# A change to a kernel

A Trainium2 kernel in Tile for eight cores. Each change is traced through the code before it is run; then its result is given, and at the end why.

## The inputs

From the reference program:

~~~python
kernel_name = 'mk_conv_preact_d2_conv_nhwc96_ab3936'
~~~

The reference program's inputs, by name, type and shape, before any split over the cores:

~~~text
x: bfloat16 [16, 64, 64, 96]
L0_conv_W1: bfloat16 [384, 96]
L0_conv_b1: bfloat16 [384]
L0_conv_W2: bfloat16 [96, 384]
L0_conv_b2: bfloat16 [96]
L0_conv_coef: bfloat16 [384, 3]
L1_conv_W_in: bfloat16 [384, 96]
L1_conv_conv_w: bfloat16 [192, 3]
L1_conv_conv_b: bfloat16 [192]
L1_conv_W_x: bfloat16 [38, 192]
L1_conv_W_dt: bfloat16 [192, 6]
L1_conv_b_dt: bfloat16 [192]
L1_conv_A_log: bfloat16 [192, 16]
L1_conv_D: bfloat16 [192]
L1_conv_W_out: bfloat16 [96, 192]
~~~

## The kernel

This version passes the check below. Lines that stand in the diff are not repeated here, as marked.

~~~python
import numpy as np
import concourse.bass as bass
import concourse.tile as tile
from concourse import mybir
BF = mybir.dt.bfloat16
F32 = mybir.dt.float32
AF = mybir.ActivationFunctionType
OP = mybir.AluOpType
H = W = 64
C = 96
L = H * W
HID = 384
NH, NW = 97, 98
NWH = NW // 2
DI, NS, DTR = 192, 16, 6
KP = 512
NCH = L // (2 * KP)
WCOL = L // 2 + 4
def input_shard_spec():
    return {"x": (("core_a", "core_b", "hbm"), None, None, None)}
def _up(n):
    k = np.arange(-32, 33)
    a = 2 * np.pi * (np.arange(n)[:, None] / n - np.arange(64)[None, :] / 64)
    return np.cos(a[:, :, None] * k).sum(-1) / 64
def _down(n):
    k = np.arange(-32, 33)
    r = np.where(np.abs(k) == 32, 0.5, 1.0)
    a = 2 * np.pi * (np.arange(64)[:, None] / 64 - np.arange(n)[None, :] / n)
    return (np.cos(a[:, :, None] * k) * r).sum(-1) / n
def _tables():
    cols, parts = {}, []
    def put(name, a):
        t = np.zeros((128, a.shape[1]), np.float32)
        t[: a.shape[0]] = a
        cols[name] = (sum(p.shape[1] for p in parts), a.shape[1])
        parts.append(t)
    p = np.arange(128)
    put("ident", np.eye(128))
    put("uw", _up(NW).T)
    uh = _up(NH).T
    put("uh0", np.concatenate([uh, 0 * uh]))
# ... lines 42 to 48 stand in the diff
    nc = tc.nc
    V, S, G, PE, SP = nc.vector, nc.scalar, nc.gpsimd, nc.tensor, nc.sync
    tab, cols = _tables()
    tabd = nc.inline_tensor(tab)
    gm = np.kron(np.eye(32), np.full((3, 3), 1.0 / 3)).astype(np.float32)
    gmd = nc.inline_tensor(gm)
    from contextlib import ExitStack
    with ExitStack() as es:
        const = es.enter_context(tc.sbuf_pool(name="const", bufs=1))
        big = es.enter_context(tc.sbuf_pool(name="big", bufs=1))
        wk = es.enter_context(tc.sbuf_pool(name="wk", bufs=2))
        ps = es.enter_context(tc.psum_pool(name="ps", bufs=1))
        dram = es.enter_context(tc.tile_pool(name="dram", bufs=1, space=bass.MemoryType.DRAM))
        nbuf = {"A": 2, "B": 2, "Y": 2, "M": 2}
        def bank(tag, name="bk"):
            return ps.tile([128, 512], F32, name=name + tag, tag=tag, bufs=nbuf[tag])
        class Cyc:
            def __init__(self, tags):
                self.tags, self.i = tags, 0
# ... lines 68 to 79 stand in the diff
        gmt = const.tile([C, C], F32, name="gmt")
        SP.dma_start(out=gmt[:], in_=gmd[:, :])
        def T(name):
            o, n = cols[name]
            return tb[:, o : o + n]
        ident = T("ident")
        raw = big.tile([128, 2, WCOL], BF, name="raw", tag="dl1_1")
        rawf = raw[:].rearrange("p a b -> p (a b)")
        used = [0]
        def ld(parts, dims, src, eng=None, p0=0):
            n = int(np.prod(dims))
            v = rawf[p0 : p0 + parts, used[0] : used[0] + n]
            used[0] += n
            if len(dims) > 1:
                v = v.rearrange("p (a b) -> p a b", b=dims[-1])
            (eng or SP).dma_start(out=v, in_=src)
            return v
        coef = ld(128, [3, 3], ins["L0_conv_coef"].rearrange("(t p) c -> p t c", p=128), S)
        W1 = ld(128, [3, C], ins["L0_conv_W1"].rearrange("(t p) c -> p t c", p=128), S)
        W2 = ld(C, [HID], ins["L0_conv_W2"][:, :], S)
        b1c = ld(128, [3], ins["L0_conv_b1"].rearrange("(t p) -> p t", p=128), S)
        b1r = const.tile([C + 1, HID], BF, name="b1r")
        S.dma_start(out=b1r[C : C + 1, :], in_=ins["L0_conv_b1"][None, :])
        b2c = ld(C, [1], ins["L0_conv_b2"][:, None], S)
        Win = ld(96, [4, C], ins["L1_conv_W_in"].rearrange("(t p) c -> p t c", p=96))
        cw = ld(96, [2, 3], ins["L1_conv_conv_w"].rearrange("(t p) c -> p t c", p=96))
        Wx = ld(38, [DI], ins["L1_conv_W_x"][:, :])
        Wdt = ld(96, [2, DTR], ins["L1_conv_W_dt"].rearrange("(t p) c -> p t c", p=96))
        Wout = ld(C, [DI], ins["L1_conv_W_out"][:, :])
        def ldvec(name, src, n):
            t = const.tile([128, 2, n], BF, name=name + "b")
            SP.dma_start(out=t[:, 0, :], in_=src[0:128])
            SP.dma_start(out=t[0:64, 1, :], in_=src[128:192])
            SP.dma_start(out=t[64:128, 1, :], in_=src[128:192])
            f = const.tile([128, 2, n], F32, name=name)
            V.tensor_copy(f[:], t[:])
            return f
        convb = ldvec("convb", ins["L1_conv_conv_b"][:, None], 1)
        bdt = ldvec("bdt", ins["L1_conv_b_dt"][:, None], 1)
        Dv = ldvec("Dv", ins["L1_conv_D"][:, None], 1)
        Al = ldvec("Al", ins["L1_conv_A_log"], NS)
        cyc = Cyc(["M", "A", "M", "A", "A", "B"])
        def tr(out, in_, n_in, scale=None):
            t = cyc()
            f = in_.shape[-1]
            PE.matmul(t[0:f, 0:n_in], in_, ident[0:n_in, 0:n_in], start=True, stop=True)
            V.tensor_copy(out, t[0:f, 0:n_in])
        coff = const.tile([128, 3, 3], F32, name="coff")
        V.tensor_copy(coff[:], coef[:])
        b1f = const.tile([128, 3], F32, name="b1f")
        V.tensor_copy(b1f[:], b1c[:])
        b2f = const.tile([C, 1], F32, name="b2f")
        V.tensor_copy(b2f[:], b2c[:])
        w1T = const.tile([C, HID], BF, name="w1T")
        w2T = const.tile([128, 3, C], BF, name="w2T")
        w2c1 = const.tile([128, 3, C], BF, name="w2c1")
        w2c2 = const.tile([128, 3, C], BF, name="w2c2")
        for t in range(3):
            tr(w1T[:, t * 128 : (t + 1) * 128], W1[:, t, :], 128)
            tr(w2T[:, t, :], W2[:, t * 128 : (t + 1) * 128], C)
            V.tensor_scalar(w2c1[:, t, :], w2T[:, t, :], coff[:, t, 1:2], None, OP.mult)
            V.tensor_scalar(w2c2[:, t, :], w2T[:, t, :], coff[:, t, 2:3], None, OP.mult)
        v0 = const.tile([128, 3], BF, name="v0")
        v0f = const.tile([128, 3], F32, name="v0f")
        V.tensor_tensor(v0f[:], coff[:, :, 1], b1f[:], OP.mult)
        V.tensor_tensor(v0[:], v0f[:], coff[:, :, 0], OP.add)
        pm = cyc()
        for t in range(3):
            PE.matmul(pm[0:C, 0:C], W1[:, t, :], w2c1[:, t, :], start=(t == 0), stop=(t == 2))
        Mt = const.tile([C, C], BF, name="Mt")
        V.tensor_copy(Mt[:], pm[0:C, 0:C])
        pm = cyc()
        for t in range(3):
# ... lines 153 to 158 stand in the diff
        WzT = const.tile([C, DI], BF, name="WzT")
        for t in range(2):
            for k in range(3):
                wsc = wk.tile([96, C], BF, name="wsc")
                V.tensor_scalar(wsc[:], Win[:, t, :], cwf[:, t, k : k + 1], None, OP.mult)
                tr(WcT[:, k, t * 96 : (t + 1) * 96], wsc[:], 96)
            tr(WzT[:, t * 96 : (t + 1) * 96], Win[:, 2 + t, :], 96)
        WdtT = const.tile([DTR, DI], BF, name="WdtT")
        for t in range(2):
            tr(WdtT[:, t * 96 : (t + 1) * 96], Wdt[:, t, :], 96)
        def both(out, lhs_of, rhs):
            n = rhs.shape[-1]
            t = cyc()
            PE.matmul(t[:, 0:n], lhs_of(0, 128), rhs, start=True, stop=True)
            V.tensor_copy(out[:, 0, :], t[:, 0:n])
            t = cyc()
            PE.matmul(t[0:64, 0:n], lhs_of(128, 192), rhs, start=True, stop=True)
            PE.matmul(t[64:128, 0:n], lhs_of(128, 192), rhs, start=True, stop=True)
            V.tensor_copy(out[:, 1, :], t[:, 0:n])
        Wd = const.tile([128, 2, DI], BF, name="Wd")
        both(Wd, lambda a, b: Wx[0:DTR, a:b], WdtT[:, :])
        def phases(src, n, name):
            t = const.tile([128, 2, n], BF, name=name)
            V.memset(t[:], 0.0)
            for ph in range(2):
                r = slice(64 * ph, 64 * ph + 64)
                V.tensor_copy(t[r, ph, :], src[r, 1, :])
            return t
        WdP = phases(Wd, DI, "WdP")
        WxT = const.tile([128, 2, 38], BF, name="WxT")
        both(WxT, lambda a, b: Wx[:, a:b], ident[0:38, 0:38])
        WoT = const.tile([128, 2, C], BF, name="WoT")
        both(WoT, lambda a, b: Wout[:, a:b], ident[0:C, 0:C])
        WoP = phases(WoT, C, "WoP")
        WB = const.tile([128, 2, 128], BF, name="WB")
        WC = const.tile([128, 2, 128], BF, name="WC")
        for i, (dst, o) in enumerate(((WB, DTR), (WC, DTR + NS))):
            for h in range(2):
                V.tensor_copy(dst[:, h, :].rearrange("p (a n) -> p a n", n=NS), WxT[:, h, None, o : o + NS].to_broadcast([128, 8, NS]))
        WBP, WCP = phases(WB, 128, "WBP"), phases(WC, 128, "WCP")
        Ae = const.tile([128, 2, NS], F32, name="Ae")
        S.activation(Ae[:], Al[:], AF.Exp)
        Aneg = const.tile([128, 2, NS], BF, name="Aneg")
        V.tensor_scalar(Aneg[:], Ae[:], -1.0, None, OP.mult)
        selA = const.tile([128, 2, 128, NS], BF, name="selA")
        for h in range(2):
# ... lines 205 to 345 stand in the diff
                return (c * KP + 1) if ph == 0 else (c * KP + 2)
# ... lines 347 to 408 stand in the diff
                    t = bank("M")
                    PE.matmul(t[:, :], Wt[:, 0, :], a1["xc"][:, ph, sl], start=True, stop=False)
# ... lines 411 to 426 stand in the diff
                S.copy(Bt[:, 1, :], bc(WB, WBP, 1, sh)[:, :])
                S.copy(Ct[:, 0, :], bc(WC, WCP, 0, sh)[:, :])
                S.copy(Ct[:, 1, :], bc(WC, WCP, 1, sh)[:, :])
                cb = wk.tile([128, KP], BF, name="cb", bufs=1)
                V.tensor_tensor(cb[:], Ct[:, 0, :], bc(WB, WBP, 0, sh)[:, :], OP.mult)
                if c == NCH - 1:
# ... lines 433 to 444 stand in the diff
                    if part == 0:
                        pY = [bank("Y"), bank("Y")]
                        PE.matmul(pY[0][:, :], dD[:, 0, :], a1["xc"][:, 0, sh], start=True, stop=False, skip_group_check=True)
# ... lines 448 to 453 stand in the diff
                    for g in range(16 if part == 0 else 8):
                        for _once in range(1):
                            gg = g if part == 0 else 16 + g
                            if part == 0:
                                lE = lO = selA[:, 0, 8 * g : 8 * g + 8].rearrange("p d n -> p (d n)")
                                lS, mS = lE, dp1
                                mE, mO = a1["dl"][:, 0, sh], a1["dl"][:, 1, sh]
                                uE = u1[8 * g : 8 * g + 8, 0, :]
                                uO = u1[8 * g : 8 * g + 8, 1, :]
                                yE, yO, iE, iO = pY[0], pY[1], g, g
                            else:
                                lE = selA[:, 1, 8 * g : 8 * g + 8].rearrange("p d n -> p (d n)")
                                lO = selA[:, 1, 64 + 8 * g : 72 + 8 * g].rearrange("p d n -> p (d n)")
                                lS, mS = selP[:, 8 * g : 8 * g + 8].rearrange("p d n -> p (d n)"), dp2
                                mE = mO = a2["dl"][:, sh]
                                uE, uO = u2[8 * g : 8 * g + 8, :], u2[64 + 8 * g : 72 + 8 * g, :]
                                yE, yO, iE, iO = pY[0], pY[0], g, 8 + g
                            ub = wk.tile([128, 2, KP], BF, name="ub", bufs=3)
                            SP.dma_start(out=ub[:, 0, :], in_=uE[:, None, uul].to_broadcast([8, 16, KP]))
                            SP.dma_start(out=ub[:, 1, :], in_=uO[:, None, usl].to_broadcast([8, 16, KP]))
                            tE = bank("A")
                            PE.matmul(tE[:, :], lE, mE, start=True, stop=True)
                            aE = wk.tile([128, KP], BF, name="aE")
                            S.activation(aE[:], tE[:, :], AF.Exp)
                            tO = bank("A")
                            PE.matmul(tO[:, :], lO, mO, start=True, stop=True)
                            aO = wk.tile([128, KP], BF, name="aO")
                            S.activation(aO[:], tO[:, :], AF.Exp)
                            tS = bank("A")
                            PE.matmul(tS[:, :], lS, mS[:], start=True, stop=True)
                            aS = wk.tile([128, KP], F32, name="aS")
                            S.activation(aS[:], tS[:, :], AF.Exp)
                            bb = wk.tile([128, 2, KP], BF, name="bb")
                            V.tensor_tensor(bb[:], ub[:], Bt[:], OP.mult)
                            m = wk.tile([128, KP], BF, name="m")
                            V.tensor_tensor(m[:], aO[:], bb[:, 0, :], OP.mult)
                            pB = bank("B")
                            PE.matmul(pB[:, :], ident, bb[:, 1, :], start=True, stop=False)
                            PE.matmul(pB[:, :], ident, m[:], start=False, stop=True)
                            hh = wk.tile([128, KP], BF, name="hh")
                            V.tensor_tensor_scan(hh[:], aS[:], pB[:, :], 0.0 if c == 0 else hc[:, gg : gg + 1], OP.mult, OP.add)
                            if c < NCH - 1:
                                G.tensor_copy(hc[:, gg : gg + 1], hh[:, KP - 1 : KP])
                            ca = wk.tile([128, KP], BF, name="ca")
                            G.tensor_tensor(ca[:], Ct[:, 0, :], aE[:], OP.mult)
                            q1 = wk.tile([128, KP], BF, name="q1")
                            G.tensor_tensor(q1[:], Ct[:, 1, :], hh[:], OP.mult)
# ... lines 501 to 508 stand in the diff
                            V.tensor_tensor(yg1[:, ph, :], pY[ph][:, :], a1["z"][:, ph, sh], OP.mult)
                    else:
                        V.tensor_tensor(yg2[:], pY[0][:, :], a2["z"][:, sh], OP.mult)
                ob = wk.tile([128, 8, C], BF, name="ob")
                obv = ob[:].rearrange("p (q two) c -> p q two c", two=2)
                for ph in (1, 0):
                    t = bank("M")
                    for q in range(4):
                        o = t[:, q * C : (q + 1) * C]
                        x0 = 2 * k0 + 2 + 2 * q - ph
                        PE.matmul(o, yg1[:, ph, q::4], WoT[:, 0, :], start=True, stop=False)
                        PE.matmul(o, yg2[:, q::4], WoP[:, ph, :], start=False, stop=False)
                        PE.matmul(o, x1[:, x0 : x0 + 1017 : 8], ident[0:C, 0:C], start=False, stop=True)
                    S.copy(obv[:, :, 1 - ph, :], t[:, 0 : 4 * C].rearrange("p (q c) -> p q c", c=C))
# ... lines 523 to 558 stand in the diff
~~~

## The check

Each version is built for the chip and then run in the instruction-level simulator with its race detector on. The run must end, and the outputs must be finite and agree with the reference within bounds. A version can fail by a data race, a semaphore race, a deadlock, NaN or inf, wrong values, a read of memory that it has not written, or a refusal by the build. The simulator fills memory that was never written with NaN and refuses most reads of bytes that still belong to an earlier tile. Tile gives a tile its slot at its first write; tiles of one tag take their slots in the order in which the code first writes them, while other ready work may be reordered; a deadlock over slots is found when the kernel is built. The race detector takes semaphore waits and drains, with what follows from them, as order. Queue order serves between TensorE's matmuls and transposes, except in the row-tile case below; on another engine it does not order a compute instruction's write after an earlier compute instruction's read, whatever the distance. It also counts as data races, when nothing orders them, two engines on one PSUM bank and 32-partition quadrant, reads included; two matmuls from different row tiles of one tiling mode into one bank and quadrant; and two Pool instructions in which different Q7 cores both read or both write the same 16 partitions, the cores being counted from each operand's start partition. A wait on an engine's compute instruction covers its earlier compute instructions. Most reads of SBUF or PSUM bytes last written under another tensor's name are refused, padding included.

## Change 1, to the kernel above

~~~diff
--- before.py
+++ after.py
@@ -42,7 +42,9 @@
     put("uh1", np.concatenate([0 * uh, uh]))
     put("dh", _down(NH).T)
     put("dw", _down(NW).T)
-    put("s8", (np.arange(8)[None, :] == p[:, None] // 16).astype(np.float32))
+    s8 = np.zeros((128, 248))
+    s8[:, 120:128] = np.arange(8)[None, :] == p[:, None] // 16
+    put("s8", s8)
     put("eighth", np.full((128, 128), 0.125))
     return np.concatenate(parts, 1).astype(np.float32), cols
 def kernel(tc, ins, outs):
@@ -68,12 +70,12 @@
             def __call__(self):
                 self.i += 1
                 return bank(self.tags[self.i % len(self.tags)])
-        xw = {}
+        xws = {}
         def load_x(b):
-            t = big.tile([64, 64, C], BF, name="xw%d" % b, tag="xP")
+            t = big.tile([64, 64, C], BF, name="xw%d" % b, tag="Y")
             for q in range(4):
                 SP.dma_start(out=t[:, q * 16 : (q + 1) * 16, :], in_=ins["x"][b, q * 16 : (q + 1) * 16].rearrange("h w c -> w h c"))
-            xw[b] = t
+            xws[b] = t
         load_x(0)
         tb = const.tile([128, tab.shape[1]], BF, name="tb")
         G.dma_start(out=tb[:], in_=tabd[:, :])
@@ -153,6 +155,151 @@
             PE.matmul(pm[0:C, 0:1], w2T[:, t, :], v0[:, t : t + 1], start=(t == 0), stop=(t == 2))
         cst0 = const.tile([C, 1], F32, name="cst0")
         V.tensor_tensor(cst0[:], pm[0:C, 0:1], b2f[:], OP.add)
+        mhalf = const.tile([C, 1], F32, name="mhalf")
+        V.memset(mhalf[:], -0.5)
+        def group_norm(st, b, tag):
+            mv = wk.tile([C, 2], F32, name="mv")
+            V.bn_aggr(mv[:], st[:])
+            m2 = wk.tile([C, 2], F32, name="m2")
+            V.tensor_copy(m2[:, 0:1], mv[:, 0:1])
+            V.scalar_tensor_tensor(m2[:, 1:2], mv[:, 0:1], mv[:, 0:1], mv[:, 1:2], OP.mult, OP.add)
+            pg = bank("M")
+            PE.matmul(pg[0:C, 0:2], gmt[:], m2[:], start=True, stop=True)
+            g = wk.tile([C, 2], F32, name="gg")
+            V.tensor_copy(g[:], pg[0:C, 0:2])
+            va = wk.tile([C, 2], F32, name="va")
+            V.tensor_tensor(va[:, 0:1], g[:, 0:1], g[:, 0:1], OP.mult)
+            V.tensor_tensor(va[:, 1:2], g[:, 1:2], va[:, 0:1], OP.subtract)
+            ad = big.tile([C, 2], F32, name="ad%s%d" % (tag, b))
+            V.tensor_scalar(va[:, 0:1], va[:, 1:2], 1e-5, None, OP.add)
+            G.tensor_tensor(ad[:, 0:1], va[:, 0:1], mhalf[:], OP.pow)
+            V.scalar_tensor_tensor(ad[:, 1:2], g[:, 0:1], -1.0, ad[:, 0:1], OP.mult, OP.mult)
+            return ad
+        x1s, xns = {}, {}
+        def evac(i, out, in_):
+            if i % 2 == 0:
+                S.copy(out, in_)
+            else:
+                V.tensor_copy(out, in_)
+        zts = []
+        for i in range(2):
+            z = big.tile([C + 1, 5 * NH], BF, name="zt%d" % i)
+            G.memset(z[C : C + 1, :], 1.0)
+            zts.append(z)
+        def stage0(b, bk, both_ev):
+            ev = (lambda i, o, n: evac(i, o, n)) if both_ev else (lambda i, o, n: S.copy(o, n))
+            xT = big.tile([C, L], BF, name="xT", tag="xT")
+            xwT = big.tile([64, C, H], BF, name="xwT%d" % b, tag="xP")
+            st = wk.tile([C, 8, 6], F32, name="st")
+            for q in range(8):
+                if b not in xws:
+                    load_x(b)
+                xw = xws[b]
+                if q % 2 == 0:
+                    ev(q // 2, xwT[:, :, q * 8 : q * 8 + 16], xw[:, q * 8 : q * 8 + 16, :].rearrange("p h c -> p c h"))
+                t = bk()
+                for h in range(8):
+                    PE.matmul(t[0:C, h * 64 : (h + 1) * 64], xw[:, q * 8 + h, :], ident[0:64, 0:64], start=True, stop=True)
+                ev(q, xT[:, q * 512 : (q + 1) * 512], t[0:C, :])
+                V.bn_stats(st[:, q, :], xT[:, q * 512 : (q + 1) * 512])
+                yield
+            Y = big.tile([128, NWH, C], BF, name="Y", tag="Y")
+            uw = T("uw")
+            for c0 in range(0, C, 10):
+                n = min(10, C - c0)
+                t = bk()
+                for c in range(c0, c0 + n):
+                    for hf in range(2):
+                        PE.matmul(t[64 * hf : 64 * hf + 64, (c - c0) * NWH : (c - c0 + 1) * NWH], xwT[:, c, :], uw[0:64, hf * NWH : (hf + 1) * NWH], start=True, stop=True)
+                ev(c0 // 10, Y[:, :, c0 : c0 + n], t[:, 0 : n * NWH].rearrange("p (c w) -> p w c", w=NWH))
+                yield
+            ad = group_norm(st, b, "g")
+            w1s = big.tile([C + 1, HID], BF, name="w1s%d" % b)
+            V.tensor_scalar(w1s[0:C, :], w1T[:], ad[:, 0:1], None, OP.mult)
+            db = wk.tile([C, 1], BF, name="db")
+            V.tensor_copy(db[:], ad[:, 1:2])
+            t = bk()
+            PE.matmul(t[96:97, 0:HID], db[:], w1T[:], start=True, stop=True)
+            V.tensor_tensor(w1s[C : C + 1, :], t[96:97, 0:HID], b1r[C : C + 1, :], OP.add)
+            Ms = big.tile([C, C], BF, name="Ms%d" % b)
+            V.tensor_scalar(Ms[:], Mt[:], ad[:, 0:1], None, OP.mult)
+            t = bk()
+            PE.matmul(t[0:C, 0:1], Mt[:], db[:], start=True, stop=True)
+            cst = big.tile([C, 1], F32, name="cst%d" % b)
+            V.tensor_tensor(cst[:], t[0:C, 0:1], cst0[:], OP.add)
+            yield
+            P = big.tile([NH, C, NW], BF, name="P", tag="xP")
+            uh = [T("uh0"), T("uh1")]
+            jobs = [(hf, i0) for hf in range(2) for i0 in range(0, NWH, 5)]
+            zs, sqs = {}, {}
+            def up(j):
+                hf, i0 = jobs[j]
+                n = min(5, NWH - i0)
+                t = bk()
+                for i in range(n):
+                    PE.matmul(t[0:C, i * NH : (i + 1) * NH], Y[:, i0 + i, :], uh[hf], start=True, stop=True)
+                Z = zts[j % 2]
+                ev(1, Z[0:C, 0 : n * NH], t[0:C, 0 : n * NH])
+            def one(j):
+                n = min(5, NWH - jobs[j][1])
+                sqs[j] = sq = wk.tile([128, 3, 5 * NH], BF, name="sq")
+                for ht in range(3):
+                    t = bk()
+                    PE.matmul(t[:, 0 : n * NH], w1s[:, ht * 128 : (ht + 1) * 128], zts[j % 2][:, 0 : n * NH], start=True, stop=True)
+                    S.activation(sq[:, ht, 0 : n * NH], t[:, 0 : n * NH], AF.Square)
+            def two(j):
+                hf, i0 = jobs[j]
+                n = min(5, NWH - i0)
+                sq = sqs.pop(j)
+                t = bk()
+                for i in range(n):
+                    for ht in range(3):
+                        PE.matmul(t[0:NH, i * C : (i + 1) * C], sq[:, ht, i * NH : (i + 1) * NH], w2c2[:, ht, :], start=(ht == 0), stop=(ht == 2))
+                w0 = hf * NWH + i0
+                ev(1, P[:, :, w0 : w0 + n], t[0:NH, 0 : n * C].rearrange("p (w c) -> p c w", c=C))
+            for j in range(len(jobs) + 2):
+                if j < len(jobs):
+                    up(j)
+                    yield
+                if 1 <= j <= len(jobs):
+                    one(j - 1)
+                    yield
+                if j >= 2:
+                    two(j - 2)
+                    yield
+            R = big.tile([NW, H, C], BF, name="R", tag="Y")
+            dh = T("dh")
+            for c0 in range(0, C, 8):
+                t = bk()
+                for c in range(8):
+                    PE.matmul(t[0:NW, c * 64 : (c + 1) * 64], P[:, c0 + c, :], dh[0:NH, :], start=True, stop=True)
+                ev(c0 // 8, R[:, :, c0 : c0 + 8], t[0:NW, :].rearrange("p (c h) -> p h c", h=H))
+                yield
+            x1 = big.tile([C, L + 8], BF, name="x1_%d" % b)
+            st = wk.tile([C, 8, 6], F32, name="st")
+            dw = T("dw")
+            for q in range(8):
+                t = bk()
+                sl = slice(q * 512, (q + 1) * 512)
+                PE.matmul(t[0:C, :], ident[0:C, 0:C], xT[:, sl], start=True, stop=False)
+                PE.matmul(t[0:C, :], Ms[:], xT[:, sl], start=False, stop=False)
+                for h in range(8):
+                    PE.matmul(t[0:C, h * 64 : (h + 1) * 64], R[:, q * 8 + h, :], dw[0:NW, :], start=False, stop=(h == 7))
+                S.activation(x1[:, sl], t[0:C, :], AF.Identity, bias=cst[:])
+                V.bn_stats(st[:, q, :], x1[:, sl])
+                yield
+            V.tensor_copy(x1[:, L : L + 1], x1[:, 0:1])
+            ad = group_norm(st, b, "h")
+            xn = big.tile([C, L + 2], BF, name="xn", tag="xT")
+            V.memset(xn[:, 0:2], 0.0)
+            V.tensor_scalar(xn[:, 2 : L + 2], x1[:, 0:L], ad[:, 0:1], ad[:, 1:2], OP.mult, OP.add)
+            x1s[b], xns[b] = x1, xn
+            yield
+        wide = Cyc(["M", "A", "B", "M", "A", "Y", "B", "Y"])
+        narrow = Cyc(["M"])
+        s8 = T("s8")
+        for _ in stage0(0, wide, True):
+            pass
         cwf = const.tile([96, 2, 3], F32, name="cwf")
         V.tensor_copy(cwf[:], cw[:])
         WcT = const.tile([C, 3, DI], BF, name="WcT")
@@ -205,141 +352,16 @@
             V.tensor_tensor(selA[:, h], ident[:, :, None].to_broadcast([128, 128, NS]), Aneg[:, h, None, :].to_broadcast([128, 128, NS]), OP.mult)
         selP = const.tile([128, 64, NS], BF, name="selP")
         V.tensor_tensor(selP[:], selA[:, 1, 0:64], selA[:, 1, 64:128], OP.add)
-        sely = const.tile([128, 16, 128], BF, name="sely")
-        V.memset(sely[:], 0.0)
-        for g in range(16):
-            V.tensor_copy(sely[:, g, 8 * g : 8 * g + 8], T("s8"))
         dD = const.tile([128, 2, 128], BF, name="dD")
         for h in range(2):
             V.tensor_scalar(dD[:, h, :], ident, Dv[:, h, 0:1], None, OP.mult)
-        mhalf = const.tile([C, 1], F32, name="mhalf")
-        V.memset(mhalf[:], -0.5)
-        def group_norm(st, b, tag):
-            mv = wk.tile([C, 2], F32, name="mv")
-            V.bn_aggr(mv[:], st[:])
-            m2 = wk.tile([C, 2], F32, name="m2")
-            V.tensor_copy(m2[:, 0:1], mv[:, 0:1])
-            V.scalar_tensor_tensor(m2[:, 1:2], mv[:, 0:1], mv[:, 0:1], mv[:, 1:2], OP.mult, OP.add)
-            pg = bank("M")
-            PE.matmul(pg[0:C, 0:2], gmt[:], m2[:], start=True, stop=True)
-            g = wk.tile([C, 2], F32, name="gg")
-            V.tensor_copy(g[:], pg[0:C, 0:2])
-            va = wk.tile([C, 2], F32, name="va")
-            V.tensor_tensor(va[:, 0:1], g[:, 0:1], g[:, 0:1], OP.mult)
-            V.tensor_tensor(va[:, 1:2], g[:, 1:2], va[:, 0:1], OP.subtract)
-            ad = big.tile([C, 2], F32, name="ad%s%d" % (tag, b))
-            V.tensor_scalar(va[:, 0:1], va[:, 1:2], 1e-5, None, OP.add)
-            G.tensor_tensor(ad[:, 0:1], va[:, 0:1], mhalf[:], OP.pow)
-            V.scalar_tensor_tensor(ad[:, 1:2], g[:, 0:1], -1.0, ad[:, 0:1], OP.mult, OP.mult)
-            return ad
-        x1s, xns = {}, {}
-        def evac(i, out, in_):
-            if i % 2 == 0:
-                S.copy(out, in_)
-            else:
-                V.tensor_copy(out, in_)
-        def stage0(b, bk, both_ev):
-            ev = (lambda i, o, n: evac(i, o, n)) if both_ev else (lambda i, o, n: S.copy(o, n))
-            if b not in xw:
-                load_x(b)
-            xT = big.tile([C, L], BF, name="xT", tag="xT")
-            st = wk.tile([C, 8, 6], F32, name="st")
-            for q in range(8):
-                t = bk()
-                for h in range(8):
-                    PE.matmul(t[0:C, h * 64 : (h + 1) * 64], xw[b][:, q * 8 + h, :], ident[0:64, 0:64], start=True, stop=True)
-                ev(q, xT[:, q * 512 : (q + 1) * 512], t[0:C, :])
-                V.bn_stats(st[:, q, :], xT[:, q * 512 : (q + 1) * 512])
-                yield
-            ad = group_norm(st, b, "g")
-            w1s = big.tile([C + 1, HID], BF, name="w1s%d" % b)
-            V.tensor_scalar(w1s[0:C, :], w1T[:], ad[:, 0:1], None, OP.mult)
-            db = wk.tile([C, 1], BF, name="db")
-            V.tensor_copy(db[:], ad[:, 1:2])
-            t = bk()
-            PE.matmul(t[96:97, 0:HID], db[:], w1T[:], start=True, stop=True)
-            V.tensor_tensor(w1s[C : C + 1, :], t[96:97, 0:HID], b1r[C : C + 1, :], OP.add)
-            Ms = big.tile([C, C], BF, name="Ms%d" % b)
-            V.tensor_scalar(Ms[:], Mt[:], ad[:, 0:1], None, OP.mult)
-            t = bk()
-            PE.matmul(t[0:C, 0:1], Mt[:], db[:], start=True, stop=True)
-            cst = big.tile([C, 1], F32, name="cst%d" % b)
-            V.tensor_tensor(cst[:], t[0:C, 0:1], cst0[:], OP.add)
-            yield
-            Y = big.tile([128, C, NWH], BF, name="Y", tag="Y")
-            uw = T("uw")
-            for c0 in range(0, C, 10):
-                n = min(10, C - c0)
-                t = bk()
-                for c in range(c0, c0 + n):
-                    for hf in range(2):
-                        PE.matmul(t[64 * hf : 64 * hf + 64, (c - c0) * NWH : (c - c0 + 1) * NWH], xw[b][:, :, c], uw[0:64, hf * NWH : (hf + 1) * NWH], start=True, stop=True)
-                ev(c0 // 10, Y[:, c0 : c0 + n, :], t[:, 0 : n * NWH].rearrange("p (c w) -> p c w", w=NWH))
-                yield
-            P = big.tile([NH, NW, C], BF, name="P", tag="xP")
-            uh = [T("uh0"), T("uh1")]
-            for hf in range(2):
-                for i0 in range(0, NWH, 5):
-                    n = min(5, NWH - i0)
-                    t = bk()
-                    for i in range(n):
-                        PE.matmul(t[0:C, i * NH : (i + 1) * NH], Y[:, :, i0 + i], uh[hf], start=True, stop=True)
-                    Z = wk.tile([C + 1, 5 * NH], BF, name="Z")
-                    G.memset(Z[C : C + 1, :], 1.0)
-                    ev(1, Z[0:C, 0 : n * NH], t[0:C, 0 : n * NH])
-                    sq = wk.tile([128, 3, 5 * NH], BF, name="sq")
-                    for ht in range(3):
-                        t = bk()
-                        PE.matmul(t[:, 0 : n * NH], w1s[:, ht * 128 : (ht + 1) * 128], Z[:, 0 : n * NH], start=True, stop=True)
-                        S.activation(sq[:, ht, 0 : n * NH], t[:, 0 : n * NH], AF.Square)
-                    yield
-                    t = bk()
-                    for i in range(n):
-                        for ht in range(3):
-                            PE.matmul(t[0:NH, i * C : (i + 1) * C], sq[:, ht, i * NH : (i + 1) * NH], w2c2[:, ht, :], start=(ht == 0), stop=(ht == 2))
-                    w0 = hf * NWH + i0
-                    ev(1, P[:, w0 : w0 + n, :], t[0:NH, 0 : n * C].rearrange("p (w c) -> p w c", c=C))
-                    yield
-            R = big.tile([NW, C, H], BF, name="R", tag="Y")
-            dh = T("dh")
-            for c0 in range(0, C, 8):
-                t = bk()
-                for c in range(8):
-                    PE.matmul(t[0:NW, c * 64 : (c + 1) * 64], P[:, :, c0 + c], dh[0:NH, :], start=True, stop=True)
-                ev(c0 // 8, R[:, c0 : c0 + 8, :], t[0:NW, :].rearrange("p (c h) -> p c h", h=H))
-                yield
-            x1 = big.tile([C, L + 8], BF, name="x1_%d" % b)
-            st = wk.tile([C, 8, 6], F32, name="st")
-            dw = T("dw")
-            for q in range(8):
-                t = bk()
-                sl = slice(q * 512, (q + 1) * 512)
-                PE.matmul(t[0:C, :], ident[0:C, 0:C], xT[:, sl], start=True, stop=False)
-                PE.matmul(t[0:C, :], Ms[:], xT[:, sl], start=False, stop=False)
-                for h in range(8):
-                    PE.matmul(t[0:C, h * 64 : (h + 1) * 64], R[:, :, q * 8 + h], dw[0:NW, :], start=False, stop=(h == 7))
-                S.activation(x1[:, sl], t[0:C, :], AF.Identity, bias=cst[:])
-                V.bn_stats(st[:, q, :], x1[:, sl])
-                yield
-            V.tensor_copy(x1[:, L : L + 1], x1[:, 0:1])
-            ad = group_norm(st, b, "h")
-            xn = big.tile([C, L + 2], BF, name="xn", tag="xT")
-            V.memset(xn[:, 0:2], 0.0)
-            V.tensor_scalar(xn[:, 2 : L + 2], x1[:, 0:L], ad[:, 0:1], ad[:, 1:2], OP.mult, OP.add)
-            x1s[b], xns[b] = x1, xn
-            yield
         mam = {}
-        def prelude(b, bk, step):
+        def prelude(b, bk, bk3):
             xn = xns[b]
-            if step == 0:
-                a1 = {n: big.tile([128, 2, WCOL], BF, name=n + "1_%d" % b) for n in ("xc", "dl")}
-                a2 = {n: big.tile([128, WCOL], BF, name=n + "2_%d" % b) for n in ("xc", "dl")}
-                mam[b] = (a1, a2)
-            else:
-                a1, a2 = mam[b]
-                a1["z"] = big.tile([128, 2, WCOL], BF, name="z1_%d" % b, tag="z1")
-                a2["z"] = big.tile([128, WCOL], BF, name="z2_%d" % b, tag="z2")
-            for n in ("xc", "dl") if step == 0 else ():
+            a1 = {n: big.tile([128, 2, WCOL], BF, name=n + "1_%d" % b) for n in ("xc", "dl")}
+            a2 = {n: big.tile([128, WCOL], BF, name=n + "2_%d" % b) for n in ("xc", "dl")}
+            mam[b] = (a1, a2)
+            for n in ("xc", "dl"):
                 V.memset(a1[n][:, :, 0:2], 0.0)
                 V.memset(a2[n][:, 0:2], 0.0)
             def off(ph, c):
@@ -347,62 +369,72 @@
             def mv(ph, c, k):
                 s = 2 * c * KP + ph + k
                 return xn[:, s : s + 2 * KP - 1 : 2]
-            def silu(dst1, dst2, wts, bias):
-                for c in range(NCH):
-                    n = len(wts)
-                    t = [bk(), bk()]
+            def grouped(acts, mm):
+                f = acts[0]()
+                tc.add_manual_dep(f.ins, mm.ins.name, mybir.DependencyInfo(mybir.DependencyClass.Sync, mybir.DependencyReason.DATA), reason="one table load")
+                for g in acts[1:]:
+                    g()
+            def act(dst, src, fn, bias):
+                return lambda: S.activation(dst, src, fn, **({"bias": bias} if bias is not None else {}))
+            def acts_of(n, fn, c, t, t2, bias):
+                r = []
+                for ph in range(2):
+                    o = off(ph, c)
+                    r.append(act(a1[n][:, ph, o : o + KP], t[ph][:, :], fn, bias[:, 0, :] if bias is not None else None))
+                for ph in range(2):
+                    o = off(ph, c)
+                    q = slice(64 * ph, 64 * ph + 64)
+                    r.append(act(a2[n][q, o : o + KP], t2[q, :], fn, bias[q, 1, :] if bias is not None else None))
+                return r
+            def silu(n, wts, bias, c):
+                k_ = len(wts)
+                t = [bk(), bk()]
+                for ph in range(2):
+                    for i, (w, k) in enumerate(wts):
+                        PE.matmul(t[ph][:, :], w[:, 0:128], mv(ph, c, k), start=(i == 0), stop=(i == k_ - 1))
+                t2 = bk3()
+                for i, (w, k) in enumerate(wts):
                     for ph in range(2):
-                        for i, (w, k) in enumerate(wts):
-                            PE.matmul(t[ph][:, :], w[:, 0:128], mv(ph, c, k), start=(i == 0), stop=(i == n - 1))
-                    for ph in range(2):
-                        o = off(ph, c)
-                        S.activation(dst1[:, ph, o : o + KP], t[ph][:, :], AF.Silu, **({"bias": bias[:, 0, :]} if bias is not None else {}))
-                    t2 = bk()
-                    for i, (w, k) in enumerate(wts):
-                        for ph in range(2):
-                            PE.matmul(t2[64 * ph : 64 * ph + 64, :], w[:, 128:192], mv(ph, c, k), start=(i == 0), stop=(i == n - 1), skip_group_check=True)
-                    for ph in range(2):
-                        o = off(ph, c)
-                        r = slice(64 * ph, 64 * ph + 64)
-                        S.activation(dst2[r, o : o + KP], t2[r, :], AF.Silu, **({"bias": bias[r, 1, :]} if bias is not None else {}))
-                    yield
+                        mm = PE.matmul(t2[64 * ph : 64 * ph + 64, :], w[:, 128:192], mv(ph, c, k), start=(i == 0), stop=(i == k_ - 1), skip_group_check=True)
+                grouped(acts_of(n, AF.Silu, c, t, t2, bias), mm)
             def wrap(n):
                 V.tensor_copy(a1[n][:, 0, L // 2 + 1 : L // 2 + 2], a1[n][:, 0, 1:2])
                 V.tensor_copy(a2[n][0:64, L // 2 + 1 : L // 2 + 2], a2[n][0:64, 1:2])
-            if step == 1:
-                yield from silu(a1["z"], a2["z"], [(WzT[:, :], 2)], None)
-                wrap("z")
-                return
-            yield from silu(a1["xc"], a2["xc"], [(WcT[:, k, :], k) for k in range(3)], convb)
-            wrap("xc")
-            for c in range(NCH):
+            def xc(c):
+                silu("xc", [(WcT[:, k, :], k) for k in range(3)], convb, c)
+                if c == 0:
+                    wrap("xc")
+            def z(c):
+                silu("z", [(WzT[:, :], 2)], None, c)
+                if c == 0:
+                    wrap("z")
+            def dl(c):
                 t = [bk(), bk()]
                 for ph in range(2):
                     o = off(ph, c)
                     PE.matmul(t[ph][:, :], Wd[:, 0, 0:128], a1["xc"][:, ph, o : o + KP], start=True, stop=False)
                     PE.matmul(t[ph][:, :], WdP[:, ph, 0:128], a2["xc"][:, c * KP + 1 + ph : c * KP + 1 + ph + KP], start=False, stop=True)
-                for ph in range(2):
-                    o = off(ph, c)
-                    S.activation(a1["dl"][:, ph, o : o + KP], t[ph][:, :], AF.Softplus, bias=bdt[:, 0, :])
-                t2 = bk()
+                t2 = bk3()
                 for ph in range(2):
                     o = off(ph, c)
                     PE.matmul(t2[64 * ph : 64 * ph + 64, :], Wd[:, 0, 128:192], a1["xc"][:, ph, o : o + KP], start=True, stop=False, skip_group_check=True)
                 for ph in range(2):
-                    PE.matmul(t2[64 * ph : 64 * ph + 64, :], WdP[:, ph, 128:192], a2["xc"][:, c * KP + 1 + ph : c * KP + 1 + ph + KP], start=False, stop=True, skip_group_check=True)
-                for ph in range(2):
-                    o = off(ph, c)
-                    r = slice(64 * ph, 64 * ph + 64)
-                    S.activation(a2["dl"][r, o : o + KP], t2[r, :], AF.Softplus, bias=bdt[r, 1, :])
-                yield
-            wrap("dl")
-            yield
+                    mm = PE.matmul(t2[64 * ph : 64 * ph + 64, :], WdP[:, ph, 128:192], a2["xc"][:, c * KP + 1 + ph : c * KP + 1 + ph + KP], start=False, stop=True, skip_group_check=True)
+                grouped(acts_of("dl", AF.Softplus, c, t, t2, bdt), mm)
+                if c == 0:
+                    wrap("dl")
+            return {"xc": xc, "dl": dl, "z": z}
+        dir2s = [big.tile([128, KP], BF, name="dir2_%d" % i) for i in range(2)]
+        for t in dir2s:
+            G.memset(t[64:128, :], 0.0)
         hcs = {b: big.tile([128, 24], F32, name="hc%d" % b) for b in range(2)}
         def mamba(b):
             a1, a2 = mam[b]
             x1 = x1s[b]
             hc = hcs[b]
-            for c in range(NCH):
+            preps = {}
+            usl, uul = slice(2, KP + 2), slice(1, KP + 1)
+            def prep(c):
                 k0 = c * KP
                 sh, un = slice(k0 + 2, k0 + 2 + KP), slice(k0 + 1, k0 + 1 + KP)
                 def bc(Wt, WtP, ph, sl):
@@ -411,16 +443,15 @@
                     PE.matmul(t[:, :], WtP[:, ph, :], a2["xc"][:, sl], start=False, stop=True)
                     return t
                 u1 = wk.tile([128, 2, KP + 2], BF, name="u1")
-                u2 = wk.tile([128, KP + 2], BF, name="u2", bufs=1)
+                u2 = wk.tile([128, KP + 2], BF, name="u2")
                 sl = slice(k0, k0 + KP + 2)
                 V.tensor_tensor(u1[:], a1["dl"][:, :, sl], a1["xc"][:, :, sl], OP.mult)
                 V.tensor_tensor(u2[:], a2["dl"][:, sl], a2["xc"][:, sl], OP.mult)
-                dp2 = wk.tile([128, KP], BF, name="dp2", bufs=1)
+                dp2 = wk.tile([128, KP], BF, name="dp2")
                 V.tensor_copy(dp2[0:64, :], a2["dl"][0:64, un])
                 V.tensor_copy(dp2[64:128, :], a2["dl"][64:128, sh])
-                dp1 = wk.tile([128, KP], BF, name="dp1", bufs=1)
+                dp1 = wk.tile([128, KP], BF, name="dp1")
                 G.tensor_tensor(dp1[:], a1["dl"][:, 0, un], a1["dl"][:, 1, sh], OP.add)
-                usl, uul = slice(2, KP + 2), slice(1, KP + 1)
                 Bt = wk.tile([128, 2, KP], BF, name="Bt")
                 Ct = wk.tile([128, 2, KP], BF, name="Ct")
                 S.copy(Bt[:, 0, :], bc(WB, WBP, 0, un)[:, :])
@@ -433,12 +464,16 @@
                     V.memset(Ct[:, 0, KP - 1 : KP], 0.0)
                 pS = bank("M")
                 PE.matmul(pS[:, :], T("eighth"), cb[:], start=True, stop=True)
-                dir1 = wk.tile([128, KP], BF, name="dir1", bufs=1)
-                dir2 = wk.tile([128, KP], BF, name="dir2", bufs=1)
-                G.memset(dir2[64:128, :], 0.0)
+                dir1 = wk.tile([128, KP], BF, name="dir1")
+                dir2 = dir2s[c % 2]
                 V.tensor_tensor(dir1[:], u1[:, 0, usl], pS[:, :], OP.mult)
                 V.tensor_tensor(dir2[0:64, :], u2[0:64, usl], pS[0:64, :], OP.mult)
-                yield
+                preps[c] = (u1, u2, dp1, dp2, Bt, Ct, dir1, dir2)
+            prep(0)
+            for c in range(NCH):
+                k0 = c * KP
+                sh, un = slice(k0 + 2, k0 + 2 + KP), slice(k0 + 1, k0 + 1 + KP)
+                u1, u2, dp1, dp2, Bt, Ct, dir1, dir2 = preps.pop(c)
                 yg1 = wk.tile([128, 2, KP], BF, name="yg1", bufs=1)
                 yg2 = wk.tile([128, KP], BF, name="yg2", bufs=1)
                 for part in range(2):
@@ -448,6 +483,8 @@
                         PE.matmul(pY[0][:, :], ident, dir1[:], start=False, stop=False, skip_group_check=True)
                         PE.matmul(pY[1][:, :], dD[:, 0, :], a1["xc"][:, 1, sh], start=True, stop=False, skip_group_check=True)
                     else:
+                        if c < NCH - 1:
+                            prep(c + 1)
                         pY = [bank("Y")]
                         PE.matmul(pY[0][:, :], dD[:, 1, :], a2["xc"][:, sh], start=True, stop=False, skip_group_check=True)
                         PE.matmul(pY[0][:, :], ident, dir2[:], start=False, stop=False, skip_group_check=True)
@@ -501,8 +538,8 @@
                             q0 = wk.tile([128, KP], BF, name="q0")
                             V.tensor_tensor(q0[:], ca[:], hh[:], OP.mult)
                             last = g == (15 if part == 0 else 7)
-                            PE.matmul(yE[:, :], sely[:, iE, :], q0[:], start=False, stop=last and part == 0, skip_group_check=True)
-                            PE.matmul(yO[:, :], sely[:, iO, :], q1[:], start=False, stop=last, skip_group_check=True)
+                            PE.matmul(yE[:, :], s8[:, 120 - 8 * iE : 248 - 8 * iE], q0[:], start=False, stop=last and part == 0, skip_group_check=True)
+                            PE.matmul(yO[:, :], s8[:, 120 - 8 * iO : 248 - 8 * iO], q1[:], start=False, stop=last, skip_group_check=True)
                             yield
                     if part == 0:
                         for ph in range(2):
@@ -523,36 +560,85 @@
                 gather(b, c, ob)
                 yield
         out_flat = outs[0].rearrange("(r two) h w c -> r two (h w c)", two=2)
+        stores = []
         def gather(b, c, ob):
-            every = dram.tile([8, 128, 8 * C], BF, name="every%d_%d" % (b, c))
+            t0 = 2 * c * KP + 1
+            n = 8 * C
+            final = b == 1 and c == NCH - 1
+            if final:
+                every = big.tile([128, 8, n], BF, name="every", tag="xP")
+                pat = "R p f -> S p R f"
+                slot = lambda r: every[:, r, :]
+            else:
+                every = dram.tile([8, 128, n], BF, name="every%d_%d" % (b, c))
+                pat = "R p f -> S R p f"
+                slot = lambda r: every[r]
             with tc.collective(replica_groups=[list(range(8))], shared_outs=[every[:]], sems=1) as cc:
                 (recv,) = cc.sems
-                cc.remote_dma_broadcast_einops(every[:], ob[:].rearrange("p i c -> p (i c)"), remote_sem=recv, repeat="R p f -> S R p f")
+                cc.remote_dma_broadcast_einops(every[:], ob[:].rearrange("p i c -> p (i c)"), remote_sem=recv, repeat=pat)
                 cc.wait_inc(recv, 16, acquire=[every[:]])
-            t0 = 2 * c * KP + 1
-            if c < NCH - 1:
-                SP.dma_start(out=out_flat[:, b, t0 * C : (t0 + 2 * KP) * C].rearrange("r (p f) -> r p f", p=128), in_=every[:])
+            def store(r):
+                if c < NCH - 1:
+                    SP.dma_start(out=out_flat[r, b, t0 * C : (t0 + 2 * KP) * C].rearrange("(p f) -> p f", p=128), in_=slot(r))
+                else:
+                    SP.dma_start(out=out_flat[r, b, t0 * C : t0 * C + 127 * n].rearrange("(p f) -> p f", p=127), in_=slot(r)[0:127])
+                    SP.dma_start(out=out_flat[r : r + 1, b, t0 * C + 127 * n : L * C], in_=slot(r)[127:128, 0 : 7 * C])
+                    SP.dma_start(out=out_flat[r : r + 1, b, 0:C], in_=slot(r)[127:128, 7 * C : n])
+            def last():
+                SP.dma_start(out=out_flat[:, b, t0 * C : t0 * C + 127 * n].rearrange("r (p f) -> p r f", p=127), in_=every[0:127])
+                S.dma_start(out=out_flat[:, b, t0 * C + 127 * n : L * C][None], in_=every[127:128, :, 0 : 7 * C])
+                S.dma_start(out=out_flat[:, b, 0:C][None], in_=every[127:128, :, 7 * C : n])
+            if final:
+                last()
             else:
-                n = 8 * C
-                SP.dma_start(out=out_flat[:, b, t0 * C : t0 * C + 127 * n].rearrange("r (p f) -> r p f", p=127), in_=every[:, 0:127])
-                SP.dma_start(out=out_flat[:, b, t0 * C + 127 * n : L * C], in_=every[:, 127, 0 : 7 * C])
-                SP.dma_start(out=out_flat[:, b, 0:C], in_=every[:, 127, 7 * C : n])
-        wide = Cyc(["M", "A", "B", "M", "A", "Y", "B", "Y"])
-        narrow = Cyc(["M"])
-        for _ in stage0(0, wide, True):
-            pass
-        for _ in prelude(0, wide, 0):
-            pass
-        for _ in prelude(0, wide, 1):
-            pass
-        def nxt():
+                stores.append([5])
+                stores.extend((store, r) for r in range(8))
+        def step_store():
+            if stores:
+                if isinstance(stores[0], list):
+                    stores[0][0] -= 1
+                    if stores[0][0] == 0:
+                        stores.pop(0)
+                else:
+                    f, r = stores.pop(0)
+                    f(r)
+        tags3 = lambda: bank("A")
+        mk = prelude(0, wide, wide)
+        for c in range(NCH):
+            mk["xc"](c)
+        for c in range(NCH):
+            mk["dl"](c)
+        def zalloc(b):
+            a1, a2 = mam[b]
+            a1["z"] = big.tile([128, 2, WCOL], BF, name="z1_%d" % b, tag="z1")
+            a2["z"] = big.tile([128, WCOL], BF, name="z2_%d" % b, tag="z2")
+        zalloc(0)
+        for c in range(NCH):
+            mk["z"](c)
+        mk1 = {}
+        def first():
             yield from stage0(1, narrow, False)
-            yield from prelude(1, narrow, 0)
-        other = nxt()
+            mk1.update(prelude(1, narrow, tags3))
+            for n, c in (("xc", 0), ("xc", 1), ("xc", 2), ("dl", 0), ("dl", 1)):
+                mk1[n](c)
+                for _ in range(3):
+                    yield
+        NP = 8 + 10 + 1 + 60 + 12 + 8 + 1 + 16
+        other = first()
+        done = 0
         for i, _ in enumerate(mamba(0)):
-            next(other, None)
+            step_store()
+            while done < NP * (i + 1) / 90:
+                next(other, None)
+                done += 1
         for _ in other:
             pass
-        zz = prelude(1, narrow, 1)
+        zalloc(1)
+        todo = {1: ("z", 0), 4: ("xc", 3), 7: ("z", 1), 10: ("dl", 2), 22: ("dl", 3), 30: ("z", 2), 48: ("z", 3)}
         for i, _ in enumerate(mamba(1)):
-            next(zz, None)
+            step_store()
+            if i in todo:
+                n, c = todo[i]
+                mk1[n](c)
+        while stores:
+            step_store()
~~~

### Trace

1. Hunks in order.
- `s8` becomes a 248-column table.
- `xw` becomes `xws`, and `load_x` moves from tag `xP` to `Y`.
- `stage0` moves earlier. It gains `xwT` (tag `xP`), fixed `zts`, transposed `Y`/`P`/`R` layouts and a three-deep `up`/`one`/`two` pipeline.
- `sely` goes.
- `prelude` becomes per-chunk closures with `grouped` activations and a third PSUM bank from `bk3`.
- `prep(c+1)` is hoisted into part 1 of chunk c. `u2`, `dp1`, `dp2` and `dir1` get two slots, and `dir2s` is fixed.
- `gather` delays its stores, and the last one lands in SBUF (tag `xP`).
- The driver is rewritten with `todo`.

2. `s8[:, 120 - 8 * iE : 248 - 8 * iE]`: for iE=0 the slice is 120:248 with ones at columns 0..7. For iE=7 it is 64:192, ones at 56..63. For iE=15 it is 0:128, ones at 120..127. This equals the old `sely[:, g, 8g:8g+8]`. In part 1 iO = 8+g is at most 15, so the slice stays in bounds.

3. Do tags `Y` and `xP`, one slot each, rotate without a cycle? First writes on `Y`: xw0, Y0, R0, xw1, Y1, R1. On `xP`: xwT0, P0, xwT1, P1, `every`. `Y` is first written after the q loop, the last reader of `xw`. `P` is first written in `two(0)`, after the Y loop, the last reader of `xwT`. `R` follows `up(19)`, the last read of `Y`. xw1 follows the x1 loop that read R0. Every holder's last reader precedes the next holder, so no cycle.

4. Are all bytes of `xwT` written? q=0,2,4,6 write h 0:16, 16:32, 32:48, 48:64, each from xw columns already loaded. Yes. `xwT[:, c, :]` is [64 w, 64 h] against `uw` [64,49], giving [64,49] per half. `"p (c w) -> p w c"` matches `Y[:, :, c0:c0+n]`. `Y[:, i0+i, :]` is [128,96] against `uh` [128,97]. `P[:, c0+c, :]` is [97,98] against `dh` [97,64]. `R[:, q*8+h, :]` is [98,96] against `dw` [98,64]. Shapes agree, including c0=90 with n=6 and i0=45 with n=4.

5. The pipeline: `up(1)` writes zt1, `one(0)` reads zt0, then `up(2)` writes zt0 after that read, with Tile adding the wait. Row 96 is set to one once, and `ev` touches only 0:96. `sq` has two slots: `one(j-1)` fills one while `two(j-2)` reads the other, and `one(j)` follows `two(j-2)`. Last trips j=20,21 run `one(19)`, `two(18)`, `two(19)`. No slot is requested before its older holder has been read.

6. PSUM: could three live banks starve? With `wide`, any three consecutive tags in M,A,B,M,A,Y,B,Y,(M,A) contain at most two of one tag (Y,B,Y). With `narrow` the two banks are both of M's, and t2 comes from A. A's older holders `tE`,`tO`,`tS` are released by `Exp` activations emitted earlier. `f` waits for `mm`, which needs only earlier work, so the manual edge closes no cycle. Even the opposite direction would not, since `f` reads t[0], not t2.

7. `grouped` writes `a2` by halves on ScalarE, one engine, and the bias slices keep partitions q. Operand rules hold.

8. Dangerous part: the delayed chunks of b=1, because the matmul also reads the zero-weight rows. `dl(c)` with ph=1 reads `a2["xc"]` on all rows through column c*512+513, whose rows 0:64 belong to xc(c+1). dl(1) therefore needs xc(2), and `first` emits xc 0,1,2 before dl 0,1. dl(2) at i=10 needs xc(3), emitted at i=4. dl(3) at i=22 needs column 2049, written by `wrap("xc")` at c=0. With ph=0, rows 64:128 at column c*512+1 come from xc(c-1), or from the memset for c=0.

9. `prep(c)` reads columns k0 to k0+513, so it needs dl(c+1). mamba(1) now yields 25 times per chunk. prep(0) runs at the first step with dl 0 and 1 present. prep(1) runs after i=15 and needs dl(2), emitted at 10. prep(2) runs after i=40 and needs dl(3), emitted at 22. prep(3) needs the wrap column 2049, written in dl(0). Each producer stands ahead in the emission.

10. `z`: end of part 0, chunk 0 (after i=15), reads phase-0 column 513, belonging to z(1), emitted at 7. Chunk 1 ends part 0 after i=40, with z(2) at 30. Chunk 2 ends after i=65, with z(3) at 48. Chunk 3 uses `wrap("z")`. z1_1 takes its slot after mamba(0)'s last read.

11. `prep(c+1)` overlaps chunk c's live `Bt`, `Ct`, `u2`, `dp2`. Two slots hold c and c+1, and chunk c+2's request comes in part 1 of c+1, when c is finished. `dir2s[c % 2]` keeps its zero half, and only 0:64 is rewritten. The Pool memsets hit separate tiles that no other Pool instruction touches.

12. Space is tight, so bytes are added with 32-byte rounding. big: raw/xc1/dl1 32832, xc2/dl2 16416, z 12312, xT 8224, Y 12288, xP 18816, x1 16416, w1s/Ms/small 2304, zt 1984, dir2 2048 = 123640. const: about 23736, mostly selA 8192, selP 2048 and tb 1848. wk: sq 5824, u1 4160, u2 2112, dp1/dp2/dir1 6144, Bt/Ct 8192, cb/yg 4096, ub 6144, aE/aO/aS/bb 12288, m/hh/ca/q1/q0 10240, ob 3072, small 1088 = 63360. Total 210736. The Trainium skill's SBUF page gives about 208 KiB usable, 212992. About 2.2 KiB remain.

13. Stores: t0=3073 in the last chunk; 1023*96 = 98208 = 127*768 + 672, and 672 = 7*96. `last()` shapes are [127,8,768], [1,8,672] and [1,8,96] on both sides. `store` closures keep their own `every` and `t0`. Each DRAM `every` has its own name, and the trailing `while stores` empties the list. A countdown of 5 plus 8 stores takes 13 steps out of 25.

14. `every` in SBUF: [128,8,768] is 12288 B, inside `xP`'s 18816. Partition is dim 0, so the DMA page's warning about later partition steps does not apply. Could a peer write while P1 is still read? P1's readers all precede the end of `for _ in other`, and the language describes ready signals that peers wait for. `"R p f -> S p R f"` follows the old form with p and R exchanged, matching the tile. How the builder parses it is not printed.

15. Other neighbours: NP = 116 equals stage0's 100 yields plus 15 plus 1, and the drain loop finishes the remainder. `usl`, `uul`, `narrow`, `s8` and `mhalf` are all defined before use.

16. Weighing: no fault was followed to a failure. The riskiest new access is `prep(1)` reading dl column 1025 of b=1, closed by `10: ("dl", 2)` in `todo`. Remaining doubt lies in the SBUF collective and the thin space margin. The forecast is a pass.

Verdict before the run: it passes the check (chance of passing: 77 in 100).

### Result

The version passed the check.

## Why change 1 passed

A near version read memory that it had not written, or went out of bounds:

~~~text
concourse.bass_interp.WorkerFailure: Worker process crashed during simulation: 1 (exit code 1), 2 (exit code 1), 3 (exit code 1), 4 (exit code 1), 5 (exit code 1), 6 (exit code 1), 7 (exit code 1), 8 (exit code 1)
Worker 1 raised RuntimeError: Attempt to read data for sbuf tensor xc2_1_5826 (id: 949) accessed memory that's partially uninitialized
(The other workers' errors are in this exception's `raised`, and on stderr.)
~~~

From that version to this one:

~~~diff
--- before.py
+++ after.py
@@ -620,9 +620,8 @@
             yield from stage0(1, narrow, False)
             mk1.update(prelude(1, narrow, tags3))
-            for n in ("xc", "dl"):
-                for c in range(2):
-                    mk1[n](c)
-                    for _ in range(4):
-                        yield
+            for n, c in (("xc", 0), ("xc", 1), ("xc", 2), ("dl", 0), ("dl", 1)):
+                mk1[n](c)
+                for _ in range(3):
+                    yield
         NP = 8 + 10 + 1 + 60 + 12 + 8 + 1 + 16
         other = first()
@@ -636,5 +635,5 @@
             pass
         zalloc(1)
-        todo = {1: ("z", 0), 6: ("xc", 2), 10: ("xc", 3), 14: ("dl", 2), 18: ("dl", 3), 26: ("z", 1), 38: ("z", 2), 50: ("z", 3)}
+        todo = {1: ("z", 0), 4: ("xc", 3), 7: ("z", 1), 10: ("dl", 2), 22: ("dl", 3), 30: ("z", 2), 48: ("z", 3)}
         for i, _ in enumerate(mamba(1)):
             step_store()
~~~

The second image (b=1) is where the near version broke. `dl(c)` for ph=1 multiplies by `a2["xc"][:, c * KP + 1 + ph : ...]`, columns c\*512+2 to c\*512+513, on all 128 rows. Rows 0:64 are phase 0, and `off(0, c)` is c\*512+1, so `xc(1)` fills them only to column 1024. `dl(1)` reads column 1025, which only `xc(2)` writes. Whatever weights stand in `WdP`, the matmul reads those bytes. The order `("xc", 2), ("dl", 0), ("dl", 1)` in `first` keeps this right.

The near version emitted only xc 0 and 1 before dl 0 and 1, and left `("xc", 2)` to `todo` step 6. Its message names `xc2_1`, the tile `n + "2_%d" % b` for xc and b=1, as partially uninitialized. It names no instruction, but of all the reads of that tile only the two in `dl(1)` for ph=1 stand ahead of their writer in the near version's order.

The other `todo` entries also come in time: dl(2) at 10 before `prep(1)` (after i=15), dl(3) at 22 before `prep(2)` (after 40), z(1) at 7 before the phase-0 read of column 513 after i=15. The near version had z(1) at 26, a second read before its write (not run: the crash came first).

The rule, from the check and message: for most reads of SBUF or PSUM, every byte an instruction reads must be written earlier in the code's order.

On a chip. No chip run of this version is shown, and a pass in the simulator leaves that open.

The trace in hindsight. The forecast was right. Step 8 decided it: it derived column c\*512+513 and found "dl(1) therefore needs xc(2)", the order the near version did not keep. Steps 9 and 10 closed the later deliveries correctly.

Step 12 is false in its sum: "bytes are added with 32-byte rounding" is not carried through. 8208 rounds to 8224 and 4104 to 4128, so the "32832" is 32896 and the "16416" for xc2/dl2 is 16512. With z, x1 and `tb` rounded too, the total is 210976, not 210736. That leaves less than 2 KiB of about 208 KiB, not "About 2.2 KiB".

Step 15's "the drain loop finishes the remainder" is also off, without consequence: `NP * (i + 1) / 90` reaches 116 at i=89 of mamba(0)'s 100 steps, so `other` is exhausted before that loop and nothing remains.

Step 14 left the parsing of `"R p f -> S p R f"` open; the pass settles that and the space doubt for the build and simulator.

To carry over. When per-chunk producers are delayed behind a consumer loop, work out the last column each consumer reads on every partition half, including rows that another phase or the next chunk fills, and check that its producer is emitted first.
